# Issuing the first-use K-stack copies (hi and mid parts) from the scalar engine's DMA queue instead of the sync queue

A Trainium2 kernel in raw Bass, reviewed for correctness before it was run.

## The reference

~~~python
import numpy as np
import jax
import jax.numpy as jnp
def _softmax(x, axis=-1):
    return jax.nn.softmax(x, axis=axis)
def _gelu(x):
    return jax.nn.gelu(x, approximate=True)
def _silu(x):
    return jax.nn.silu(x)
def _sigmoid(x):
    return jax.nn.sigmoid(x)
def _layernorm(x, axis=-1, eps=1e-05):
    m = jnp.mean(x, axis=axis, keepdims=True)
    v = jnp.var(x, axis=axis, keepdims=True)
    return (x - m) / jnp.sqrt(v + eps)
def _scatter_add(tgt, idx, src, axis=0):
    return tgt.at[idx].add(src)
def _segment_sum(src, seg, n):
    return jax.ops.segment_sum(src, seg, n)
kernel_name = 'mk_seq_postln_d2_jaxref_r8_b075c5'
def setup_inputs(seed: int=0):
    np.random.seed(seed)
    _w = jnp.asarray
    def _L0_attn_setup():
        import jax, jax.numpy as jnp
        import numpy as np
        import math
        D_MODEL = 256
        NUM_HEAD = 16
        HEAD_DIM = D_MODEL // NUM_HEAD
        def _trunc_normal(key, shape, std):
            return jax.random.truncated_normal(key, -3.0, 3.0, shape, dtype=jnp.float32) * std
        key = jax.random.key(seed)
        kx, kp, ko = jax.random.split(key, 3)
        b, s = (4, 256)
        x = jax.random.normal(kx, (b, s, D_MODEL), dtype=jnp.float32)
        sigma_p = math.sqrt(2.0 / (D_MODEL + 3 * D_MODEL))
        w_project = _trunc_normal(kp, (3 * D_MODEL, D_MODEL), sigma_p)
        sigma_o = math.sqrt(2.0 / (D_MODEL + D_MODEL))
        w_out = _trunc_normal(ko, (D_MODEL, D_MODEL), sigma_o)
        return {'x': x, 'w_project': w_project, 'w_out': w_out}
    _L0_attn_in = _L0_attn_setup()
    def _L0_ffn_setup():
        import jax, jax.numpy as jnp
        import numpy as np
        HIDDEN = 256
        INTER = 704
        B, S = (2, 256)
        def _ternary(key, shape):
            return jax.random.randint(key, shape, -1, 2).astype(jnp.float32)
        key = jax.random.key(seed)
        ks = jax.random.split(key, 7)
        x = jax.random.normal(ks[0], (B, S, HIDDEN), dtype=jnp.float32)
        gate_w = _ternary(ks[1], (INTER, HIDDEN))
        up_w = _ternary(ks[2], (INTER, HIDDEN))
        down_w = _ternary(ks[3], (HIDDEN, INTER))
        gate_s = jax.random.uniform(ks[4], (INTER,), minval=0.01, maxval=0.1, dtype=jnp.float32)
        up_s = jax.random.uniform(ks[5], (INTER,), minval=0.01, maxval=0.1, dtype=jnp.float32)
        down_s = jax.random.uniform(ks[6], (HIDDEN,), minval=0.01, maxval=0.1, dtype=jnp.float32)
        return {'x': x, 'gate_w': gate_w, 'up_w': up_w, 'down_w': down_w, 'gate_s': gate_s, 'up_s': up_s, 'down_s': down_s}
    _L0_ffn_in = _L0_ffn_setup()
    def _L1_attn_setup():
        import jax, jax.numpy as jnp
        import numpy as np
        HIDDEN = 256
        HEADS = 16
        HEAD_DIM = HIDDEN // HEADS
        key = jax.random.key(seed)
        ks = jax.random.split(key, 9)
        B, S = (2, 256)
        x = jax.random.normal(ks[0], (B, S, HIDDEN), dtype=jnp.float32)
        scale = 1.0 / np.sqrt(HIDDEN)
        Wq = jax.random.normal(ks[1], (HIDDEN, HIDDEN), dtype=jnp.float32) * scale
        Wk = jax.random.normal(ks[2], (HIDDEN, HIDDEN), dtype=jnp.float32) * scale
        Wv = jax.random.normal(ks[3], (HIDDEN, HIDDEN), dtype=jnp.float32) * scale
        Wo = jax.random.normal(ks[4], (HIDDEN, HIDDEN), dtype=jnp.float32) * scale
        bq = jnp.zeros((HIDDEN,), dtype=jnp.float32)
        bk = jnp.zeros((HIDDEN,), dtype=jnp.float32)
        bv = jnp.zeros((HIDDEN,), dtype=jnp.float32)
        bo = jnp.zeros((HIDDEN,), dtype=jnp.float32)
        return {'x': x, 'Wq': Wq, 'bq': bq, 'Wk': Wk, 'bk': bk, 'Wv': Wv, 'bv': bv, 'Wo': Wo, 'bo': bo}
    _L1_attn_in = _L1_attn_setup()
    def _L1_ffn_setup():
        import jax, jax.numpy as jnp
        import numpy as np
        D_MODEL = 256
        D_EXPERT = 1024
        EPS = 1e-08
        def ternary_quant(w):
            scale = jnp.mean(jnp.abs(w)) + EPS
            q = jnp.clip(jnp.round(w / scale), -1.0, 1.0) * scale
            return w + jax.lax.stop_gradient(q - w)
        key = jax.random.key(seed)
        k_x, k_up, k_gate, k_down = jax.random.split(key, 4)
        std_in = 1.0 / np.sqrt(D_MODEL)
        std_exp = 1.0 / np.sqrt(D_EXPERT)
        return {'x': jax.random.normal(k_x, (4, 256, D_MODEL), dtype=jnp.float32), 'W_up': jax.random.normal(k_up, (D_EXPERT, D_MODEL), dtype=jnp.float32) * std_in, 'W_gate': jax.random.normal(k_gate, (D_EXPERT, D_MODEL), dtype=jnp.float32) * std_in, 'W_down': jax.random.normal(k_down, (D_MODEL, D_EXPERT), dtype=jnp.float32) * std_exp}
    _L1_ffn_in = _L1_ffn_setup()
    _d = {'L0_attn_x': _L0_attn_in['x'], 'L0_attn_w_project': _L0_attn_in['w_project'], 'L0_attn_w_out': _L0_attn_in['w_out'], 'L0_ffn_gate_w': _L0_ffn_in['gate_w'], 'L0_ffn_up_w': _L0_ffn_in['up_w'], 'L0_ffn_down_w': _L0_ffn_in['down_w'], 'L0_ffn_gate_s': _L0_ffn_in['gate_s'], 'L0_ffn_up_s': _L0_ffn_in['up_s'], 'L0_ffn_down_s': _L0_ffn_in['down_s'], 'L1_attn_Wq': _L1_attn_in['Wq'], 'L1_attn_bq': _L1_attn_in['bq'], 'L1_attn_Wk': _L1_attn_in['Wk'], 'L1_attn_bk': _L1_attn_in['bk'], 'L1_attn_Wv': _L1_attn_in['Wv'], 'L1_attn_bv': _L1_attn_in['bv'], 'L1_attn_Wo': _L1_attn_in['Wo'], 'L1_attn_bo': _L1_attn_in['bo'], 'L1_ffn_W_up': _L1_ffn_in['W_up'], 'L1_ffn_W_gate': _L1_ffn_in['W_gate'], 'L1_ffn_W_down': _L1_ffn_in['W_down']}
    _x0 = _d['L0_attn_x']
    _d['L0_attn_x'] = jax.random.normal(jax.random.fold_in(jax.random.key(seed), 1), (4, 256, 256), dtype=_x0.dtype)
    del _x0
    return _d
def reference(L0_attn_x, L0_attn_w_project, L0_attn_w_out, L0_ffn_gate_w, L0_ffn_up_w, L0_ffn_down_w, L0_ffn_gate_s, L0_ffn_up_s, L0_ffn_down_s, L1_attn_Wq, L1_attn_bq, L1_attn_Wk, L1_attn_bk, L1_attn_Wv, L1_attn_bv, L1_attn_Wo, L1_attn_bo, L1_ffn_W_up, L1_ffn_W_gate, L1_ffn_W_down):
    def _L0_attn_ref(x, w_project, w_out):
        import jax, jax.numpy as jnp
        import numpy as np
        import math
        D_MODEL = 256
        NUM_HEAD = 16
        HEAD_DIM = D_MODEL // NUM_HEAD
        def _trunc_normal(key, shape, std):
            return jax.random.truncated_normal(key, -3.0, 3.0, shape, dtype=jnp.float32) * std
        b, s, d = x.shape
        qkv = jnp.einsum('bsd,od->bso', x, w_project)
        qkv = qkv.reshape(b, s, 3, NUM_HEAD, HEAD_DIM)
        qkv = jnp.transpose(qkv, (2, 0, 3, 1, 4))
        q, k, v = (qkv[0], qkv[1], qkv[2])
        att = jnp.einsum('bhqd,bhkd->bhqk', q, k) / math.sqrt(HEAD_DIM)
        causal = jnp.triu(jnp.ones((s, s), dtype=bool), k=1)
        att = jnp.where(causal[None, None, :, :], jnp.float32(-1000000000.0), att)
        att = jax.nn.softmax(att, axis=-1)
        out = jnp.einsum('bhqk,bhkd->bhqd', att, v)
        out = jnp.transpose(out, (0, 2, 1, 3)).reshape(b, s, d)
        return jnp.einsum('bsd,od->bso', out, w_out)
    def _L0_ffn_ref(x, gate_w, up_w, down_w, gate_s, up_s, down_s):
        import jax, jax.numpy as jnp
        import numpy as np
        HIDDEN = 256
        INTER = 704
        B, S = (2, 256)
        def _ternary(key, shape):
            return jax.random.randint(key, shape, -1, 2).astype(jnp.float32)
        b, s, h = x.shape
        xf = x.reshape(b * s, h)
        g = jnp.einsum('th,ih->ti', xf, gate_w) * gate_s
        u = jnp.einsum('th,ih->ti', xf, up_w) * up_s
        hdn = jax.nn.silu(g) * u
        out = jnp.einsum('ti,hi->th', hdn, down_w) * down_s
        return out.reshape(b, s, -1)
    def _L1_attn_ref(x, Wq, bq, Wk, bk, Wv, bv, Wo, bo):
        import jax, jax.numpy as jnp
        import numpy as np
        HIDDEN = 256
        HEADS = 16
        HEAD_DIM = HIDDEN // HEADS
        B, S, H = x.shape
        nh, hd = (HEADS, HEAD_DIM)
        q = (x @ Wq.T + bq).reshape(B, S, nh, hd).transpose(0, 2, 1, 3)
        k = (x @ Wk.T + bk).reshape(B, S, nh, hd).transpose(0, 2, 1, 3)
        v = (x @ Wv.T + bv).reshape(B, S, nh, hd).transpose(0, 2, 1, 3)
        scores = jnp.einsum('bhqd,bhkd->bhqk', q, k) / np.sqrt(hd)
        causal = jnp.tril(jnp.ones((S, S), dtype=bool))
        scores = jnp.where(causal[None, None], scores, -jnp.inf)
        probs = jax.nn.softmax(scores, axis=-1)
        attn = jnp.einsum('bhqk,bhkd->bhqd', probs, v)
        y = attn.transpose(0, 2, 1, 3).reshape(B, S, H)
        return y @ Wo.T + bo
    def _L1_ffn_ref(x, W_up, W_gate, W_down):
        import jax, jax.numpy as jnp
        import numpy as np
        D_MODEL = 256
        D_EXPERT = 1024
        EPS = 1e-08
        def ternary_quant(w):
            scale = jnp.mean(jnp.abs(w)) + EPS
            q = jnp.clip(jnp.round(w / scale), -1.0, 1.0) * scale
            return w + jax.lax.stop_gradient(q - w)
        wu = ternary_quant(W_up)
        wg = ternary_quant(W_gate)
        wd = ternary_quant(W_down)
        up = jnp.einsum('bsd,ed->bse', x, wu)
        gate = jnp.einsum('bsd,ed->bse', x, wg)
        hidden = jax.nn.silu(up) * gate
        return jnp.einsum('bse,de->bsd', hidden, wd)
    x = L0_attn_x
    x = _layernorm(x + _L0_attn_ref(x, L0_attn_w_project, L0_attn_w_out), axis=-1)
    x = _layernorm(x + _L0_ffn_ref(x, L0_ffn_gate_w, L0_ffn_up_w, L0_ffn_down_w, L0_ffn_gate_s, L0_ffn_up_s, L0_ffn_down_s), axis=-1)
    x = _layernorm(x + _L1_attn_ref(x, L1_attn_Wq, L1_attn_bq, L1_attn_Wk, L1_attn_bk, L1_attn_Wv, L1_attn_bv, L1_attn_Wo, L1_attn_bo), axis=-1)
    x = _layernorm(x + _L1_ffn_ref(x, L1_ffn_W_up, L1_ffn_W_gate, L1_ffn_W_down), axis=-1)
    return x
_drawn_inputs = setup_inputs
def setup_inputs(seed=0):
    import zlib
    import numpy as np
    out = dict(_drawn_inputs(seed))
    spreads = {'L1_attn_bq': (0.0, 0.418),
     'L1_attn_bk': (0.0, 0.8),
     'L1_attn_bv': (0.0, 0.1),
     'L1_attn_bo': (0.0, 0.1)}
    factors = {}
    for name, (base, spread) in spreads.items():
        noise = np.random.default_rng([zlib.crc32(name.encode()), seed]).standard_normal(out[name].shape)
        drawn = base * np.exp(spread * noise) if base else spread * noise
        out[name] = jnp.asarray(drawn.astype(out[name].dtype))
    for name, factor in factors.items():
        out[name] = (out[name] * factor).astype(out[name].dtype)
    return out
~~~

## The kernel before

This version passed the check below.

Parts that the change does not touch are left out, as marked.

~~~python
from contextlib import ExitStack
import concourse.bass as bass
from concourse import mybir
fp32 = mybir.dt.float32
f32r = mybir.dt.float32r
bf16 = mybir.dt.bfloat16
ALU = mybir.AluOpType
ACT = mybir.ActivationFunctionType
NB, T, D = 4, 256, 256
H, HD = 16, 16
NS = 8
P = 128
KT = D // P
TT = T // P
INTER = 704
MT0 = -(-INTER // P)
EXPERT = 1024
MT1 = EXPERT // P
EPS = 1e-5
QEPS = 1e-8
SC = 1.0 / HD ** 0.5
NEG = -3.0e38
NGI = 4
Q_BLOCKS = (0, 0, 1, 0, 1, 2)
K_BLOCKS = (0, 1, 0, 2, 1, 0)
KP = len(Q_BLOCKS) * HD
PREP0 = 7
PREP1 = 4
TERN = 6
TENSOR_STEPS = """
# ... lines 31 to 45 left out
SCALAR_STEPS = """
    PREPA:000 XPARTS:000 PREPA:001 QK:000 PREPA:002 XPARTS:010 SPLIT:000 PREPA:003 QK:001 SPLIT:001 XPARTS:020 V:000
    PREP0:000 XPARTS:030 V:010 V:020 QK:010 SPLIT:010 QK:011 PREP0:001 SPLIT:011 QK:020 PREP0:002-3 SPLIT:020 QK:021
    MX:000 SPLIT:021 QK:030 ST:000-1 PREP0:004 SPLIT:030 QK:031 PREP0:005 PV:000 ST:002 SPLIT:031 ST:003-5 PV:001
    ST:006 PV:002 MX:010 PREP0:006 ST:007 ST:010 PV:003 ST:011 V:030 ST:012-3 YT:000 MX:020 PV:010 ST:014-5 PV:011
    ST:016 PV:012 ST:017 ST:020-1 PV:013 ST:022 MX:030 ST:023-4 PV:020 YT:010 PV:021 XT:000 ST:025-7 PV:022 ST:030
    GU:000 PV:023 ST:031 XT:010 ST:032 HI:000 ST:033 PV:030 ST:034 YT:020 ST:035 GU:001 PV:031 ST:036 HI:001 PV:032
    ST:037 GU:002 PV:033 HI:002 GU:010 HI:010 YT:030 XT:020 GU:011 PREP1:000-1 GU:012 PREP1:002 XT:100 PREP1:003
    HI:011-2 GU:020-1 HI:020-1 GU:022 QK:100 XT:030 HI:022 QK:101 SPLIT:100-1 XT:110 GU:030-1 HI:030 GU:032 HI:031
    QK:110 HI:032 QK:111 SPLIT:110 TERN:100 XT:120 V:100 SPLIT:111 MX:100 V:110 QK:120 ST:100 XT:130 SPLIT:120
    QK:121 ST:101-2 V:120 SPLIT:121 ST:103 PV:100 ST:104 PV:101 ST:105 QK:130-1 SPLIT:130 PV:102 ST:106-7 SPLIT:131
    TERN:106 PV:103 V:130 MX:110 YT:100 ST:110-4 PV:110-1 MX:120 ST:115-7 ST:120 PV:112 ST:121 PV:113 ST:122 XT:200
    ST:123 TERN:1012 PV:120 ST:124-5 PV:121 ST:126-7 YT:110 PV:122-3 MX:130 ST:130-2 YT:120 ST:133 XT:210 ST:134-5
# ... lines 59 to 62 left out
VECTOR_STEPS = """
# ... lines 64 to 75 left out
GPSIMD_STEPS = """
    SPLIT:000-1 PREP0:000 SPLIT:010 PREP0:001 SPLIT:011 PREP0:002-3 SPLIT:020-1 ST:000-1 PREP0:004 ST:002-3
    PREP0:005 ST:004-5 SPLIT:030 ST:006 PREP0:006 ST:007 ST:010-1 SPLIT:031 ST:012-7 ST:020-1 LN:000 ST:022-7 LN:010
    ST:030-1 HI:000 ST:032-7 HI:001-2 LN:020 LN:100 HI:010 PREP1:000-1 LN:030 HI:011-2 PREP1:002-3 HI:020-2
    SPLIT:100-1 LN:110 LN:120 HI:030-2 SPLIT:110-1 LN:130 TERN:102-3 SPLIT:120 ST:100-2 SPLIT:121 ST:103 TERN:104-5
    ST:104-5 SPLIT:130 ST:106-7 TERN:108-10 SPLIT:131 ST:110-4 TERN:1011 ST:115-7 LN:200 ST:120-7 TERN:1014-16
    LN:210 ST:130-2 TERN:1017 ST:133-5 LN:220 ST:136-7 HI:100-3 HI:110-2 LN:300 HI:113 LN:230 HI:120-3 HI:130-1
    LN:310 HI:132-3 LN:320 LN:330
"""
SYNC_STEPS = """
    QK:000 QK:001 SPLIT:000-1 PREPA:003 MINUS:000-2 SCALES:000 QK:010 SPLIT:010 PREP0:001 SPLIT:011 QK:011 QK:020
    MX:000 PREP0:003 SPLIT:020 QK:021 SPLIT:021 QK:030 MX:010 QK:031 SPLIT:030-1 MX:020 MX:030 PREP0:006 QK:100
    SPLIT:100-1 QK:101 PREP1:003 QK:110 SPLIT:110-1 MX:100 QK:111 SPLIT:120 QK:120 SPLIT:121 QK:121 TERN:105
    QK:130-1 SPLIT:130 MX:110 SPLIT:131 MX:120 TERN:1011 MX:130 LN:300 LN:310 LN:320 LN:330
"""
def steps(text):
    found = []
    for word in text.split():
        kind, at = word.split(":")
        first, _, last = at[2:].partition("-")
        found += [(kind, int(at[0]), int(at[1]), part) for part in range(int(first), int(last or first) + 1)]
    return found
def program(nc, x_nat, x_tr, a0, f0gu, f0dn, gs, us, ds_row, a1, bqk, brow, f1, out):
# ... lines 99 to 102 left out
    for kind in {q[0] for w in walked for q in w}:
        runs = [[q for q in w if q[0] == kind] for w in walked]
        run = max(runs, key=len) if kind in ("LN", "XT") else sorted({q for r in runs for q in r})
        assert all(r == [q for q in run if q in r] for r in runs), kind
        count.update({q: n + 1 for n, q in enumerate(run)})
    def nth(step, l=0, b=0, i=0):
        return count[(step, l, b, i)]
    st_steps = [q for q in order if q[0] == "ST"]
    of_residual = [q for q in dve_order if q[0] in ("O", "D", "LN")]
    assert all(q[1:3] == (2 * p[1] + (p[0] == "D"), p[2]) for p, q in zip(of_residual[::2], of_residual[1::2]))
    def ln_of(step, l, b):
        return nth("LN", 2 * l + (step == "D"), b)
    batches = [(l, b) for l in range(2) for b in range(NB)]
    def users(l, b):
        return [q for q in batches if q < (l, b) and q[1] % 3 == b % 3]
    ctx = ExitStack()
    with ctx:
        def sb(name, shape, dt=fp32):
            return ctx.enter_context(nc.sbuf_tensor(name, shape, dt))
        def sem(name):
            return ctx.enter_context(nc.semaphore(name))
# ... lines 124 to 145 left out
        ds_b = sb("ds_b", [P, D])
        part_of = [[sb(f"{name}_part{n}", [P, 2 * T], bf16) for n in range(3)] for name in "qk"]
        left = [sb(f"{name}_left", [P, 2 * T]) for name in "qk"]
        q_region = sb("q_region", [P, NB * NS, T], f32r)
        q_stacks = q_region[:, :, :].rearrange("p n t -> p (n t)").bitcast(bf16).rearrange("p (n h t) -> p n h t", n=NB, h=H)
        q_stack = [q_stacks[:, n, :, :] for n in range(NB)]
        k_stack = [sb(f"k_stack{n}", [P, H, T], bf16) for n in range(3)]
        v_aug = [sb(f"v_aug{n}", [P, TT, H, 2 * HD]) for n in range(3)]
        masked = sb("masked", [P, 2, T + P], bf16)
# ... lines 155 to 172 left out
        piece, junk, b_row = hf, th, th[1][0:1, :]
        def hidden(l, b, part, kt):
            if l == 0:
                at = MT0 * (2 * (b % 2) + part) + kt
                return q_region[:, at:at + 2, :]
            if b % 2 == 0 or part == 0:
                at = NS * (1 if b % 2 else (3, 0)[part]) + kt
                return q_region[:, at:at + 2, :]
            at = KT * EXPERT + kt % 4 * T
# ... lines 182 to 188 left out
        pairs = [ctx.enter_context(nc.psum_tensor(f"pair{n}", [P, 2, 512], fp32)) for n in range(4)]
# ... lines 190 to 195 left out
        q_stacked = [sem(f"q_stacked{n}") for n in range(NB)]
        k_stacked = [sem(f"k_stacked{n}") for n in range(3)]
        max_rows = sem("max_rows")
        stored = sem("stored")
# ... lines 200 to 217 left out
        gu_mm, d_mm = sem("gu_mm"), sem("d_mm")
        qk_hi = sem("qk_hi")
        qk_left = sem("qk_left")
        qk_mid = sem("qk_mid")
        qk_lo = sem("qk_lo")
        v_done = sem("v_done")
        max_taken = sem("max_taken")
# ... lines 225 to 246 left out
        pool_own = sem("pool_own")
        def last_reader(step, k):
            kind, l, b, i = step
            n = count[step]
            return {"QK": (qk_left, n), "V": (v_done, n), "MX": (maxT_done, n), "PV": (u_done, n),
                    "UT": (y_done, 2 * n - 1 + k), "YT": (yT_done, n), "XT": (xT_done, NB + n),
                    "O": (res_done, ln_of("O", l, b) if kind == "O" else 0),
                    "D": (res_done, ln_of("D", l, b) if kind == "D" else 0),
                    "S": (max_taken, 2 * n - 1 + k), "ST": (exp_done, n), "GU": (hf_done, n),
                    "TERN": (thresholds, i // TERN + 1)}[kind]
        SINGLE = {"S": 2, "D": 1, "QK": 1, "V": 1, "MX": 1, "PV": 1, "UT": 2, "YT": 1, "O": 1, "XT": 1, "TERN": 1}
        banks_of, before, held, taken = {}, {}, {}, {n: -8 + n for n in range(8)}
        for now, step in enumerate(order):
            kind, choices, mine = step[0], [], []
            if kind in ("ST", "GU"):
                choices = [(2, 3), (4, 5)] + ([(0, 1)] if kind == "GU" else [])
            elif kind in SINGLE and (kind != "TERN" or step[3] % TERN == 1):
                choices = [(n,) for n in (0, 1, 6, 7)]
            for k in range(SINGLE.get(kind, 1) if choices else 0):
                mine.append(min(choices, key=lambda c: max(taken[n] for n in c)))
                taken.update({n: now + 0.5 * k for n in mine[-1]})
            banks_of[step] = mine
            before[step] = [{held[n] for n in c if n in held} for c in mine]
            held.update({n: (step, k) for k, c in enumerate(mine) for n in c})
        def place(step, k=0):
            c = banks_of[step][k]
            return pairs[c[0] // 2] if len(c) == 2 else pairs[c[0] // 2][:, c[0] % 2, :]
        def first_keys(a):
            return a.rearrange("p (c t) -> p c t", t=P)[:, 0:3:2, :]
        def xcols(b):
            return slice(b * T, (b + 1) * T)
        raw_a = raw[:, :].rearrange("p (k n) -> p k n", k=KT)
        W0 = MT0 * P
        def part_of_gate_up(k):
            kt, part = k // 2, k % 2
            return slice(part * W0, (part + 1) * W0), slice((2 * kt + part) * W0, (2 * kt + part + 1) * W0)
        def ternary_piece(step_no):
            m, r = step_no // TERN, step_no % TERN - 2
            c = slice(512 * r, 512 * (r + 1))
# ... lines 286 to 288 left out
        def _(sp):
            for n, b in enumerate((0, None, 1, None)):
                c = slice(n * D, (n + 1) * D)
                sp.dma_start(raw_a[:, :, c], a0[:, :, c]).then_inc(a0_in[n], 16)
                if b is not None:
                    sp.dma_start(xT_raw[:, :, xcols(b)], x_tr[:, :, xcols(b)]).then_inc(xT_in[b], 16)
            for b in range(2, NB):
                sp.dma_start(xT_raw[:, :, xcols(b)], x_tr[:, :, xcols(b)]).then_inc(xT_in[b], 16)
            sp.dma_start(x[:, :, :], x_nat).then_inc(x_in, 16)
            sp.dma_start(gs_c[:, :], gs).then_inc(scales_in, 16)
            sp.dma_start(us_c[:, :], us).then_inc(scales_in, 16)
            sp.dma_start(ds_b[:, :], ds_row.partition_broadcast(P)).then_inc(scales_in, 16)
            sp.dma_start(qk_bias[:, :], bqk).then_inc(bias_in, 16)
            sp.dma_start(b_row[:, :], brow).then_inc(bias_in, 16)
            for step, l, b, i in sp_order:
                if step == "PREPA" and i == 3:
                    sp.wait_ge(wa0_lo, 4)
                    sp.dma_start(raw[:, 0:2 * W0], f0gu[:, 0, :]).then_inc(raw_in, 16)
                if step == "PREP0" and i == 1:
                    sp.wait_ge(w_lo, 2)
                    sp.dma_start(raw[:, 0:2 * W0], f0gu[:, 1, :]).then_inc(raw_in, 16)
                if step == "PREP0" and i == 3:
                    sp.wait_ge(w_lo, 4)
                    sp.dma_start(raw[:, 0:MT0 * D], f0dn).then_inc(raw_in, 16)
                if step == "PREP0" and i == PREP0 - 1:
                    sp.wait_ge(dn_scaled, 3)
                    sp.dma_start(raw[:, :], a1).then_inc(raw_in, 16)
                if step == "PREP1" and i == PREP1 - 1:
                    sp.wait_ge(w_lo, PREP0 + PREP1)
                    sp.dma_start(raw[:, :], f1[:, 0, :]).then_inc(raw_in, 16)
                if step == "TERN" and i in (TERN - 1, 2 * TERN - 1):
                    m = i // TERN
                    sp.wait_ge(tern_done, 4 * (m + 1))
                    sp.dma_start(raw[:, :], f1[:, m + 1, :]).then_inc(raw_in, 16)
                if step == "MINUS":
                    sp.wait_ge(consts, 1)
                    sp.dma_start(k_stack[i][KP:KP + 2, :, :].rearrange("p h t -> p (h t)"),
                                 minus_ones[:, :]).then_inc(minus_rows, 16)
                if step in ("QK", "SPLIT"):
                    n = (b - l) % NB
                    stack, stacked, blocks = ((q_stack[n], q_stacked[n], Q_BLOCKS),
                                              (k_stack[b % 3], k_stacked[b % 3], K_BLOCKS))[i]
                if step == "QK":
                    if i == 0 and l == 1 and b == 0:
                        sp.wait_ge(st_mm, nth("ST", 0, NB - 1, NS - 1))
                    if i == 0 and l == 1 and b > 0:
                        sp.wait_ge(d_mm, nth("D", 0, NB - 2 if b == 1 else NB - 1))
                    if i == 1 and users(l, b):
                        sp.wait_ge(st_mm, nth("ST", *users(l, b)[-1], NS - 1))
                    sp.wait_ge(qk_hi, nth("QK", l, b, i))
                    for r in range(len(blocks)):
                        if blocks[r] == 0:
                            sp.dma_start(stack[r:KP:len(blocks), :, :].rearrange("p h t -> p (h t)"),
                                         part_of[i][0][:, :]).then_inc(stacked, 16)
                if step == "SPLIT":
                    for n, done in ((1, qk_mid), (2, qk_lo)):
                        sp.wait_ge(done, nth("SPLIT", l, b, i))
                        for r in range(len(blocks)):
                            if blocks[r] == n:
                                sp.dma_start(stack[r:KP:len(blocks), :, :].rearrange("p h t -> p (h t)"),
                                             part_of[i][n][:, :]).then_inc(stacked, 16)
                if step == "SCALES":
                    sp.wait_ge(bias_split, 2)
                    sp.dma_start(b_parts[1:2, :].bitcast(fp32), b_lo[:, :].bitcast(fp32)).then_inc(bias_moved, 16)
                if step == "MX":
                    sp.wait_ge(maxT_done, nth("MX", l, b))
                    sp.dma_start(q_stack[(b - l) % NB][KP:KP + 2, :, :].rearrange("p h t -> p (h t)"),
                                 maxT[:, :]).then_inc(max_rows, 16)
                if step == "LN" and l == 3:
                    sp.wait_ge(ln_done, nth("LN", l, b))
                    sp.dma_start(out[:, TT * b:TT * (b + 1), :], x[:, TT * b:TT * (b + 1), :]).then_inc(stored, 16)
            sp.wait_ge(stored, 16 * NB)
        @block.tensor
        def _(pe):
            def take(step, k=0):
                for reader in sorted((last_reader(*q) for q in before[step][k]), key=lambda r: r[1]):
                    pe.wait_ge(*reader)
                return place(step, k)
            def three(o, w_hi, w_lo, m_hi, m_lo, first, last):
                nc.tensor.matmul(o, w_hi, m_hi, start=first, stop=False)
                nc.tensor.matmul(o, w_hi, m_lo, start=False, stop=False)
                return nc.tensor.matmul(o, w_lo, m_hi, start=False, stop=last)
            def tokens_by_features(o, a_hi, a_lo, base, cols, bias):
                for tt in range(TT):
                    tok = slice(base + tt * P, base + (tt + 1) * P)
                    oo = o[:, tt * D:(tt + 1) * D]
                    for kt in range(KT):
                        last = three(oo, a_hi[:, kt, tok], a_lo[:, kt, tok], wa_hi[:, kt, cols], wa_lo[:, kt, cols],
                                     kt == 0, kt == KT - 1 and bias is None)
                    if bias is not None:
                        last = nc.tensor.matmul(oo, ones_rows[:, :], b_parts[:, bias], start=False, stop=True)
                return last
            for step, l, b, i in order:
                key = (step, l, b, i)
                if step == "QK":
                    if l == 0:
                        pe.wait_ge(wa0_lo, i + 1)
                        pe.wait_ge(xT_done, b + 1)
                    else:
                        pe.wait_ge(w_lo, PREP0 + PREP1)
                        pe.wait_ge(xT_done, NB + nth("XT", 1, b))
# ... lines 390 to 396 left out
                if step == "V":
                    if l == 0:
                        pe.wait_ge(wa0_lo, 3)
                        pe.wait_ge(xT_done, b + 1)
                    else:
                        pe.wait_ge(w_lo, PREP0 + PREP1)
                        pe.wait_ge(bias_split, 2)
                        pe.wait_ge(bias_moved, 16)
                        pe.wait_ge(xT_done, NB + nth("XT", 1, b))
                    tokens_by_features(take(key), xT_hi, xT_lo, b * T, slice(2 * D, 3 * D),
                                       slice(0, D) if l else None).then_inc(v_mm, 1)
                if step == "S":
                    q, k = q_stack[(b - l) % NB], k_stack[b % 3]
                    if i == 0:
                        pe.wait_ge(q_stacked[(b - l) % NB], 96 * (l + 1))
                        pe.wait_ge(k_stacked[b % 3], 96 * (len(users(l, b)) + 1))
                    for j in range(2):
                        o, h = take(key, j), 2 * i + j
                        nc.tensor.matmul(o[:, 0:T], q[0:KP, h, P:T], k[0:KP, h, :], start=True, stop=True)
                        nc.tensor.matmul(o[:, T:T + P], q[0:KP, h, 0:P], k[0:KP, h, 0:P],
                                         start=True, stop=True).then_inc(s_mm, 1)
                if step == "MX":
# ... lines 419 to 425 left out
                if step == "ST":
                    q, k = q_stack[(b - l) % NB], k_stack[b % 3]
                    if i == 0:
                        pe.wait_ge(max_rows, 16 * nth("MX", l, b))
                        pe.wait_ge(minus_rows, 48)
                    o = take(key)
                    for j in range(2):
                        r, h = slice(0, KP + 2), 2 * i + j
                        nc.tensor.matmul(first_keys(o[:, j, 0:T + P]), k[r, h, 0:P],
                                         q[r, h, :].rearrange("p (c t) -> p c t", t=P), start=True, stop=True)
# ... lines 436 to 438 left out
                if step == "PV":
# ... lines 440 to 444 left out
                    for kt in range(TT):
                        for g in range(4):
# ... lines 447 to 449 left out
                            if kt == 0:
                                last = nc.tensor.matmul(oo.rearrange("p (c t) -> p c t", t=P), v, first_keys(pr[:, j, :]),
                                                        start=True, stop=False)
                            else:
                                last = nc.tensor.matmul(oo, v, pr[:, j, P:T], start=False, stop=True)
                    last.then_inc(pv_mm, 1)
# ... lines 456 to 471 left out
                if step == "O":
# ... lines 473 to 475 left out
                    tokens_by_features(take(key), yT_hi, yT_lo, 0, slice(3 * D, 4 * D),
                                       slice(D, 2 * D) if l else None).then_inc(o_mm, 1)
                if step == "XT":
                    pe.wait_ge(ln_done, nth("LN", l, b))
# ... lines 480 to 485 left out
                if step == "GU":
                    if i == 0:
                        pe.wait_ge(xT_done, NB + nth("XT", 2 * l, b))
                        if b == 0 and l == 0:
                            pe.wait_ge(w_lo, PREP0)
                            pe.wait_ge(w_hi, PREP0)
                        if b == 0 and l == 1:
                            pe.wait_ge(tern_done, 12)
                    o2 = take(key)
                    for part in range(2):
                        for a in range(2):
                            mt = 2 * i + a
                            o = o2[:, part, a * T:(a + 1) * T]
                            for kt in range(KT):
                                x_hi, x_lo = xT_hi[:, kt, xcols(b)], xT_lo[:, kt, xcols(b)]
                                if l == 0:
                                    c = ((kt * 2 + part) * MT0 + mt) * P
                                    last = three(o, gu_hi[:, c:c + P], gu_lo[:, c:c + P], x_hi, x_lo,
                                                 kt == 0, kt == KT - 1)
                                else:
                                    w = (gu_hi, gu_lo)[part]
                                    c = kt * EXPERT + mt * P
                                    nc.tensor.matmul(o, w[:, c:c + P], x_hi, start=(kt == 0), stop=False)
                                    last = nc.tensor.matmul(o, w[:, c:c + P], x_lo, start=False, stop=(kt == KT - 1))
                    last.then_inc(gu_mm, 1)
                if step == "D":
                    nmt = (MT0, MT1)[l]
                    pe.wait_ge(hl_done, nth("HI", l, b, nmt // 2 - 1))
                    o = take(key)
                    for tt in range(TT):
                        tok = slice(tt * P, (tt + 1) * P)
                        oo = o[:, tt * D:(tt + 1) * D]
                        for kt in range(nmt):
                            w = dn[:, kt * D:(kt + 1) * D]
                            h_hi, h_lo = (hidden(l, b, part, kt - kt % 2)[:, kt % 2, tok] for part in range(2))
                            if l == 0:
                                last = three(oo, h_hi, h_lo, w,
                                             dn[:, (MT0 + kt) * D:(MT0 + kt + 1) * D], kt == 0, kt == nmt - 1)
                            else:
                                nc.tensor.matmul(oo, h_hi, w, start=(kt == 0), stop=False)
                                last = nc.tensor.matmul(oo, h_lo, w, start=False, stop=(kt == nmt - 1))
                    last.then_inc(d_mm, 1)
                if step == "TERN" and i % TERN == 1:
                    m = i // TERN
                    pe.wait_ge(abs_done, 4 * (m + 1))
                    nc.tensor.matmul(take(key)[:, 0:4], ones[:, :], abs_sum[:, m, :],
                                     start=True, stop=True).then_inc(sum_mm, 1)
        @block.scalar
        def _(act):
            for step, l, b, i in act_order:
                key = (step, l, b, i)
                if step == "PREPA":
                    c = slice(i * D, (i + 1) * D)
                    act.wait_ge(a0_in[i], 16)
                    nc.scalar.activation(wa_hi[:, :, c], raw_a[:, :, c], ACT.Copy).then_inc(wa0_hi, 1)
                if step == "XPARTS":
                    act.wait_ge(xT_in[b], 16)
                    nc.scalar.activation(xT_hi[:, :, xcols(b)], xT_raw[:, :, xcols(b)], ACT.Copy).then_inc(xT_hi_done, 1)
                if step == "QK":
                    k_ = nth("QK", l, b, i)
                    if k_ > 2:
                        pl, pb = batches[batches.index((l, b)) - 1]
                        if i == 0:
                            act.wait_ge(q_stacked[(pb - pl) % NB], 96 * (pl + 1))
                        else:
                            act.wait_ge(k_stacked[pb % 3], 96 * (len(users(pl, pb)) + 1))
                    if l == 1 and b == 0:
                        act.wait_ge(bias_in, 32)
                    dst = part_of[i][0]
                    act.wait_ge(qk_mm, k_)
                    if l == 0:
                        last = nc.scalar.activation(dst[:, :], place(key)[:, :], ACT.Copy)
                    else:
                        for j in range(2):
                            last = nc.scalar.activation(dst[:, j * T:(j + 1) * T], place(key)[:, j * T:(j + 1) * T],
                                                        ACT.Identity, bias=qk_bias[:, 2 * i + j:2 * i + j + 1])
                    last.then_inc(qk_hi, 1)
                if step == "SPLIT":
                    act.wait_ge(qk_left, nth("SPLIT", l, b, i))
                    nc.scalar.activation(part_of[i][1][:, :], left[i][:, :], ACT.Copy).then_inc(qk_mid, 1)
                if step == "V":
                    act.wait_ge(v_mm, nth("V", l, b))
                    if users(l, b):
                        act.wait_ge(pv_mm, nth("PV", *users(l, b)[-1], NGI - 1))
                    nc.scalar.activation(v_aug[b % 3][:, :, :, 0:HD].rearrange("p t h d -> p (t h) d"),
                                         place(key)[:, :].rearrange("p (th d) -> p th d", d=HD),
                                         ACT.Copy).then_inc(v_done, 1)
                if step == "MX":
                    act.wait_ge(mx_mm, nth("MX", l, b))
                    if nth("MX", l, b) > 1:
                        act.wait_ge(max_rows, 16 * (nth("MX", l, b) - 1))
                    nc.scalar.activation(maxT[:, :], place(key)[0:2 * H, 0:T], ACT.Copy).then_inc(maxT_done, 1)
                if step == "ST":
                    n = nth("ST", l, b, i)
                    act.wait_ge(st_mm, n)
                    if n > 4:
                        _, pl, pb, ps = st_steps[n - 5]
                        act.wait_ge(pv_mm, nth("PV", pl, pb, ps // 2))
                    nc.scalar.activation(probs[(n - 1) % 4][:, :, :], place(key)[:, :, 0:T + P], ACT.Exp,
                                         scale=SC).then_inc(exp_done, 1)
                if step == "PV":
                    act.wait_ge(pv_mm, nth("PV", l, b, i))
                    if i == 0 and (l, b) != (0, 0):
                        act.wait_ge(ut_mm, 2 * nth("UT", *batches[batches.index((l, b)) - 1]))
                    nc.scalar.activation(u_sb[:, i, :], place(key)[:, 0:T], ACT.Copy).then_inc(u_done, 1)
                if step == "YT":
                    act.wait_ge(yt_mm, nth("YT", l, b))
                    nc.scalar.activation(yT_hi[:, :, :], place(key)[:, :].rearrange("p (k t) -> p k t", k=KT),
                                         ACT.Copy).then_inc(yT_hi_done, 1)
                if step == "XT":
                    act.wait_ge(xt_mm, nth("XT", l, b))
                    nc.scalar.activation(xT_hi[:, :, xcols(b)], place(key)[:, :].rearrange("p (k t) -> p k t", k=KT),
                                         ACT.Copy).then_inc(xT_hi_done, 1)
                if step == "GU":
                    n = nth("GU", l, b, i)
                    act.wait_ge(gu_mm, n)
                    if n > 2:
                        act.wait_ge(gated, n - 2)
                    g = place(key)[:, 0, :]
                    if l == 0:
                        if n == 1:
                            act.wait_ge(gains, 2)
                        for a in range(2):
                            mt = 2 * i + a
                            last = nc.scalar.activation(th[n % 2][:, a * T:(a + 1) * T], g[:, a * T:(a + 1) * T],
                                                        ACT.Tanh, scale=half_gs[:, mt:mt + 1])
                    else:
                        last = nc.scalar.activation(th[n % 2][:, :], g, ACT.Tanh, scale=half[:, 0:1])
                    last.then_inc(tanh_done, 1)
                if step == "HI":
                    n = nth("HI", l, b, i)
                    if i == 0 and b < 2:
                        act.wait_ge(st_mm, nth("ST", l, 1 + b, NS - 1))
                    if i == 0 and b >= 2:
                        act.wait_ge(d_mm, nth("D", l, b - 2))
                    act.wait_ge(hf_done, n)
                    nc.scalar.activation(hidden(l, b, 0, 2 * i),
                                         hf[n % 2][:, :].rearrange("p (a t) -> p a t", a=2), ACT.Copy).then_inc(hh_done, 1)
                if step == "PREP0":
                    if i < 4:
                        src, dst = part_of_gate_up(i)
                        act.wait_ge(raw_in, 16 * (i // 2 + 1))
                        nc.scalar.activation(gu_hi[:, dst], raw[:, src], ACT.Copy).then_inc(w_hi, 1)
                    else:
                        k_ = i - 4
                        act.wait_ge(dn_scaled, k_ + 1)
                        nc.scalar.activation(dn[:, k_ * 512:(k_ + 1) * 512], piece[i % 2][:, :], ACT.Copy).then_inc(w_hi, 1)
                if step == "PREP1":
# ... lines 634 to 637 left out
                    nc.scalar.activation(wa_hi[:, :, c], raw_a[:, :, c], ACT.Copy).then_inc(w_hi, 1)
                if step == "TERN" and i % TERN == 0:
                    m = i // TERN
                    act.wait_ge(raw_in, 16 * (5 + m))
                    if m == 0:
                        act.wait_ge(gated, nth("GU", 0, NB - 1, MT0 // 2 - 1))
                    for k_ in range(4):
                        if m or k_ > 1:
                            act.wait_ge(abs_done, 4 * m + k_ - 1)
                        nc.scalar.activation(junk[k_ % 2][:, :], raw[:, k_ * 512:(k_ + 1) * 512], ACT.Abs,
                                             accum_out=abs_sum[:, m, k_:k_ + 1]).then_inc(abs_done, 1)
        @block.vector
        def _(dve):
            links = [0]
            def link(ins):
                links[0] += 1
                ins.then_inc(dve_own, 1)
                dve.wait_ge(dve_own, links[0])
            def residual(step, l, b, gain_ap=None):
                n = ln_of(step, l, b)
                k_ = n % 2
                xb = x[:, TT * b:TT * (b + 1), :]
                o = place((step, l, b, 0))[:, :].rearrange("p (t d) -> p t d", t=TT)
                if gain_ap is None:
                    ins = nc.vector.tensor_tensor(res[k_][:, :, :], o, xb, ALU.add)
                else:
                    ins = nc.vector.scalar_tensor_tensor(res[k_][:, :, :], o, gain_ap, xb, ALU.mult, ALU.add)
                ins.then_inc(res_done, 1)
# ... lines 666 to 673 left out
            for step, l, b, i in dve_order:
# ... lines 675 to 695 left out
                if step == "QK":
                    k_ = nth("QK", l, b, i)
                    dve.wait_ge(qk_hi, k_)
                    if k_ > 2:
                        dve.wait_ge(qk_lo, k_ - 2)
                    src, first = place(key), part_of[i][0]
                    if l == 0:
                        last = nc.vector.tensor_tensor(left[i][:, :], src[:, :], first[:, :], ALU.subtract)
                    else:
                        for j in range(2):
                            c = slice(j * T, (j + 1) * T)
# ... lines 707 to 746 left out
                if step == "O":
                    dve.wait_ge(o_mm, nth("O", l, b))
                    if l == 0 and b == 0:
                        dve.wait_ge(x_in, 16)
                    residual("O", l, b)
                if step == "D":
                    dve.wait_ge(d_mm, nth("D", l, b))
                    residual("D", l, b, out_gain[:, 0:1] if l else None)
                if step == "LN":
                    n = nth("LN", l, b)
# ... lines 757 to 765 left out
                if step == "GU":
# ... lines 767 to 774 left out
                    nc.vector.tensor_tensor(hf[n % 2][:, :], hf[n % 2][:, :], o[:, 1, :], ALU.mult).then_inc(hf_done, 1)
                if step == "PREP0" and i >= 4:
                    k_ = i - 4
                    dve.wait_ge(raw_in, 16 * 3)
# ... lines 779 to 786 left out
                    ins.then_inc(dn_scaled, 1)
                if step == "TERN" and i % TERN == 1:
                    m = i // TERN
                    c = slice(m, m + 1)
# ... lines 791 to 798 left out
                    ins.then_inc(thresholds, 1)
                if step == "TERN" and i % TERN >= 2:
                    m, c, dst = ternary_piece(i)
                    n = 4 * m + i % TERN - 1
# ... lines 803 to 805 left out
        @block.gpsimd
        def _(pool):
            pool.memset(minus_ones[:, :], -1.0).then_inc(consts, 1)
            pool.memset(ones[:, :], 1.0).then_inc(consts, 1)
# ... lines 810 to 824 left out
            for step, l, b, i in pool_order:
                if step == "SPLIT":
                    pool.wait_ge(qk_mid, nth("SPLIT", l, b, i))
                    pool.tensor_tensor(part_of[i][2][:, :], left[i][:, :], part_of[i][1][:, :],
                                       ALU.subtract).then_inc(qk_lo, 1)
                if step == "ST":
                    n = nth("ST", l, b, i)
# ... lines 832 to 844 left out
                if step == "PREP0":
                    pool.wait_ge(w_hi, i + 1)
                    if i < 4:
                        src, dst = part_of_gate_up(i)
                        last = pool.tensor_tensor(gu_lo[:, dst], raw[:, src], gu_hi[:, dst].bitcast(fp32), ALU.subtract)
                    else:
                        k_ = i - 4
                        last = pool.tensor_tensor(dn[:, MT0 * D + k_ * 512:MT0 * D + (k_ + 1) * 512], piece[i % 2][:, :],
# ... lines 853 to 866 left out
_OUT = (NB, T, D)
def kernel(**inputs):
# ... lines 869 to 871 left out
    a = {k: np.asarray(v) for k, v in inputs.items()}
    def k_major(w):
        n, k = w.shape
        return np.ascontiguousarray(w.T.reshape(k // P, P, n).transpose(1, 0, 2))
    def by_stack(w):
        return w.reshape((2, NS, HD) + w.shape[1:]).swapaxes(1, 2).reshape(w.shape)
    def attention_weights(q, k, v, o):
        return np.concatenate([k_major(by_stack(q)), k_major(by_stack(k)), k_major(v), k_major(o)], axis=2)
    def by_partition(w, tiles):
        padded = np.zeros((tiles * P,) + w.shape[1:], w.dtype)
        padded[:w.shape[0]] = w
# ... lines 883 to 906 left out
    aps = [nc.dram_tensor(k, v.shape, fp32, kind="ExternalInput").ap() for k, v in arrays.items()]
    out = nc.dram_tensor("out", (P, NB * TT, D), fp32, kind="ExternalOutput").ap()
# ... lines 909 to 913 left out
~~~

## The change

The sync engine issues all twelve stacking copies of a batch, six for Q and six for K. For the three batches that are first to fill their K stack, the change moves five of the six K copies (three of the high part, two of the middle part) to the scalar engine. That engine produces those parts and can issue the copies as soon as its own activation has completed. The low part, produced on GpSimd, and all later batches stay on the sync queue, so the counts on `k_stacked` stay as they were.

~~~diff
--- before.py
+++ after.py
@@ -336,13 +336,13 @@
                     if i == 1 and users(l, b):
                         sp.wait_ge(st_mm, nth("ST", *users(l, b)[-1], NS - 1))
                     sp.wait_ge(qk_hi, nth("QK", l, b, i))
                     for r in range(len(blocks)):
-                        if blocks[r] == 0:
+                        if blocks[r] == 0 and (i == 0 or users(l, b)):
                             sp.dma_start(stack[r:KP:len(blocks), :, :].rearrange("p h t -> p (h t)"),
                                          part_of[i][0][:, :]).then_inc(stacked, 16)
                 if step == "SPLIT":
-                    for n, done in ((1, qk_mid), (2, qk_lo)):
+                    for n, done in ((1, qk_mid), (2, qk_lo))[i if not users(l, b) else 0:]:
                         sp.wait_ge(done, nth("SPLIT", l, b, i))
                         for r in range(len(blocks)):
                             if blocks[r] == n:
                                 sp.dma_start(stack[r:KP:len(blocks), :, :].rearrange("p h t -> p (h t)"),
@@ -531,8 +531,13 @@
                     nc.tensor.matmul(take(key)[:, 0:4], ones[:, :], abs_sum[:, m, :],
                                      start=True, stop=True).then_inc(sum_mm, 1)
         @block.scalar
         def _(act):
+            def stack_k(l, b, part):
+                for r in range(len(K_BLOCKS)):
+                    if K_BLOCKS[r] == part:
+                        act.dma_start(k_stack[b % 3][r:KP:len(K_BLOCKS), :, :].rearrange("p h t -> p (h t)"),
+                                      part_of[1][part][:, :]).then_inc(k_stacked[b % 3], 16)
             for step, l, b, i in act_order:
                 key = (step, l, b, i)
                 if step == "PREPA":
                     c = slice(i * D, (i + 1) * D)
@@ -559,11 +564,17 @@
                         for j in range(2):
                             last = nc.scalar.activation(dst[:, j * T:(j + 1) * T], place(key)[:, j * T:(j + 1) * T],
                                                         ACT.Identity, bias=qk_bias[:, 2 * i + j:2 * i + j + 1])
                     last.then_inc(qk_hi, 1)
+                    if i == 1 and not users(l, b):
+                        act.wait_ge(qk_hi, k_)
+                        stack_k(l, b, 0)
                 if step == "SPLIT":
                     act.wait_ge(qk_left, nth("SPLIT", l, b, i))
                     nc.scalar.activation(part_of[i][1][:, :], left[i][:, :], ACT.Copy).then_inc(qk_mid, 1)
+                    if i == 1 and not users(l, b):
+                        act.wait_ge(qk_mid, nth("SPLIT", l, b, i))
+                        stack_k(l, b, 1)
                 if step == "V":
                     act.wait_ge(v_mm, nth("V", l, b))
                     if users(l, b):
                         act.wait_ge(pv_mm, nth("PV", *users(l, b)[-1], NGI - 1))
~~~

## The check

The check is the build for the chip, then a run in the instruction-level simulator with its race detector on. The run must end, and the outputs must be finite and agree with the reference within bounds. The ways it can end:

A. it passes
B. a data race: two accesses to the same memory (SBUF, PSUM or DRAM) that nothing orders, a PSUM bank conflict among them
C. a semaphore race: a wait that different increments can meet, or an increment or clear that is not ordered with a wait and can change what the wait sees
D. deadlock or hang: instructions wait on each other for ever, whether the build finds the cycle, the simulator stops, or the run times out
E. NaN or inf turns up in an output or on the way
F. wrong values: finite, but they differ from the reference by more than the check allows
G. a read of memory that was never written or still holds another tile's data, or an access out of bounds
H. the build refuses the kernel: no space, an operand or instruction that the hardware rules do not allow, or a check of the builder such as low-precision accumulation
I. the chip stops the program with an error

## The review, before the run

**Which batches move.** `users(l, b)` is empty only for (0,0), (0,1) and (0,2). (0,3) has (0,0) as an earlier user, and every l=1 batch has at least one. The moved copies therefore always write a K stack that no earlier batch has read. That is why `stack_k` can omit `sp.wait_ge(st_mm, ...)`, which SP also skips for these batches.

**Copy count on `k_stacked`.** `K_BLOCKS = (0, 1, 0, 2, 1, 0)` puts part 0 at r=0,2,5, part 1 at r=1,4 and part 2 at r=3.
- First use: ACT issues 3 + 2 copies. SP issues none in QK for i=1. In SPLIT the slice `[i if not users(l, b) else 0:]` becomes `[1:]`, leaving only `(2, qk_lo)` and its one copy. The total is 6 × 16 = 96, with no block doubled or missing.
- For i=0 the slice is `[0:]`, so Q still gets all six.
- Later batches: slice `[0:]` and `users` true, so SP issues all six.

**Semaphore shared by two queues.** ACT and SP now both increment `k_stacked[b % 3]`. Both waits, `pe.wait_ge(k_stacked[b % 3], 96 * ...)` and ACT's own in QK, ask for the whole 96, so no subset of copies can satisfy them. The Trainium skill's DMA page warns about intermediate counts when DMAs share a semaphore; none is used here. The second round on slot 0, for (0,3), is issued by SP after `st_mm` of ST(0,0,7) and `qk_hi` of QK:031. Both follow the 96 waits in PE and ACT. Slots 1 and 2 are refilled only in l=1.

**Read after write of the parts.** An ACT activation followed by an ACT DMA is not safe by program order alone. The change adds `act.wait_ge(qk_hi, k_)` and `act.wait_ge(qk_mid, nth("SPLIT", l, b, i))`. Only ACT increments these semaphores, once per step, in the sorted order that `count` uses and the assert enforces. QK:001, 011 and 021 are counts 2, 4 and 6, so each wait covers its own write.

**Reuse of `part_of[1]`.** The next batch's QK i=1 on ACT waits for 96 on the previous `k_stacked` before overwriting part 0. ACT's SPLIT write of part 1 comes later in the same stream. GpSimd's write of part 2 follows that through `qk_mid`. For (0,3), ACT waits on `k_stacked[2]`, which includes the two-queue copies of (0,2). Closed.

**Deadlock.** The new ACT waits depend only on activations ACT has just issued. Its existing wait on `k_stacked` needs SP's low copy. That copy needs `qk_lo` from GpSimd, which needs `qk_mid`, already incremented earlier in ACT's stream. SP still passes QK:001 by waiting on `qk_hi`, now with nothing to issue. No cycle.

**Write against write in `k_stack`.** ACT's part 0 and 1 copies may be in flight beside SP's part 2 copy. Their partitions are r mod 6, so they are disjoint: r=3 against 0, 2, 5, 1, 4. The minus rows are at 96 and 97. These copies were not awaited between each other before either. The remaining risk is a detector that compares bounding ranges and treats one queue as ordered.

**Legality and values.** Destination and source patterns are the same as before: 16 × 4096 and 128 × 512 bf16 elements. There is no cast or transpose, and the DMA page lists ACT as a hardware DGE issuer like SP. Block indices and parts match the old loop, so the numerics do not change. PSUM placement and `last_reader` are unaffected.

**Least trusted place.** `k_stacked` and the interleaved partitions of `k_stack`, now written from two queues at once. The full 96 and the disjoint rows close both.

A 0.91, B 0.04, C 0.02, D 0.01, E 0.002, F 0.005, G 0.005, H 0.007, I 0.001.

Forecast: A.

## The result

The version passed the check. It also gave the right result on a Trainium2 chip.

## An earlier try

An earlier version of this change deadlocked:

~~~text
DeadlockException: Deadlock detected!
simulate(): machine quiescent with 45 timeline(s) still parked — deadlock:
  core 0 I-123: parked on SemWait { wait: SyncWait { sync_type: semaphore, id: 157, ant_name: Some("maxT_done"), wait_mode: sem_ge_imm, wait_value: Some(2), wait_reg: None }, receive_overhead_ns: 0 }
  core 0 I-3013: parked on SemWait { wait: SyncWait { sync_type: semaphore, id: 141, ant_name: Some("st_mm"), wait_mode: sem_ge_imm, wait_value: Some(8), wait_reg: None }, receive_overhead_ns: 4 }
  core 0 I-3810: parked on SemWait { wait: SyncWait { sync_type: semaphore, id: 139, ant_name: Some("s_mm"), wait_mode: sem_ge_imm, wait_value: Some(30), wait_reg: None }, receive_overhead_ns: 11 }
  core 0 I-4819: parked on SemWait { wait: SyncWait { sync_type: semaphore, id: 158, ant_name: Some("exp_done"), wait_mode: sem_ge_imm, wait_value: Some(3), wait_reg: None }, receive_overhead_ns: 35 }
  core 0 I-4821: parked on DeviceAcquire { device: Engine { engine: Pool, component: WAIT_STAGE }, role: OTHER, parts: DeviceParts { mask: 65535, mode: 0 } }
[cut]
~~~

From that version to this one:

~~~diff
--- before.py
+++ after.py
@@ -327,25 +327,27 @@
                 if step in ("QK", "SPLIT"):
                     n = (b - l) % NB
                     stack, stacked, blocks = ((q_stack[n], q_stacked[n], Q_BLOCKS),
                                               (k_stack[b % 3], k_stacked[b % 3], K_BLOCKS))[i]
                 if step == "QK":
                     if i == 0 and l == 1 and b == 0:
                         sp.wait_ge(st_mm, nth("ST", 0, NB - 1, NS - 1))
                     if i == 0 and l == 1 and b > 0:
                         sp.wait_ge(d_mm, nth("D", 0, NB - 2 if b == 1 else NB - 1))
+                    if i == 1 and users(l, b):
+                        sp.wait_ge(st_mm, nth("ST", *users(l, b)[-1], NS - 1))
                     sp.wait_ge(qk_hi, nth("QK", l, b, i))
                     for r in range(len(blocks)):
-                        if blocks[r] == 0 and i == 0:
+                        if blocks[r] == 0 and (i == 0 or users(l, b)):
                             sp.dma_start(stack[r:KP:len(blocks), :, :].rearrange("p h t -> p (h t)"),
                                          part_of[i][0][:, :]).then_inc(stacked, 16)
                 if step == "SPLIT":
-                    for n, done in ((1, qk_mid), (2, qk_lo))[i:]:
+                    for n, done in ((1, qk_mid), (2, qk_lo))[i if not users(l, b) else 0:]:
                         sp.wait_ge(done, nth("SPLIT", l, b, i))
                         for r in range(len(blocks)):
                             if blocks[r] == n:
                                 sp.dma_start(stack[r:KP:len(blocks), :, :].rearrange("p h t -> p (h t)"),
                                              part_of[i][n][:, :]).then_inc(stacked, 16)
                 if step == "SCALES":
                     sp.wait_ge(bias_split, 2)
                     sp.dma_start(b_parts[1:2, :].bitcast(fp32), b_lo[:, :].bitcast(fp32)).then_inc(bias_moved, 16)
                 if step == "MX":
@@ -557,27 +559,25 @@
                     dst = part_of[i][0]
                     act.wait_ge(qk_mm, k_)
                     if l == 0:
                         last = nc.scalar.activation(dst[:, :], place(key)[:, :], ACT.Copy)
                     else:
                         for j in range(2):
                             last = nc.scalar.activation(dst[:, j * T:(j + 1) * T], place(key)[:, j * T:(j + 1) * T],
                                                         ACT.Identity, bias=qk_bias[:, 2 * i + j:2 * i + j + 1])
                     last.then_inc(qk_hi, 1)
-                    if i == 1:
-                        if users(l, b):
-                            act.wait_ge(st_mm, nth("ST", *users(l, b)[-1], NS - 1))
+                    if i == 1 and not users(l, b):
                         act.wait_ge(qk_hi, k_)
                         stack_k(l, b, 0)
                 if step == "SPLIT":
                     act.wait_ge(qk_left, nth("SPLIT", l, b, i))
                     nc.scalar.activation(part_of[i][1][:, :], left[i][:, :], ACT.Copy).then_inc(qk_mid, 1)
-                    if i == 1:
+                    if i == 1 and not users(l, b):
                         act.wait_ge(qk_mid, nth("SPLIT", l, b, i))
                         stack_k(l, b, 1)
                 if step == "V":
                     act.wait_ge(v_mm, nth("V", l, b))
                     if users(l, b):
                         act.wait_ge(pv_mm, nth("PV", *users(l, b)[-1], NGI - 1))
                     nc.scalar.activation(v_aug[b % 3][:, :, :, 0:HD].rearrange("p t h d -> p (t h) d"),
                                          place(key)[:, :].rearrange("p (th d) -> p th d", d=HD),
                                          ACT.Copy).then_inc(v_done, 1)
~~~

## Which parts matter

Each of these was run through the same check:

- the change without its part at lines 563 to 563 (from `if step == "SPLIT":`) of the kernel before: deadlocked ("DeadlockException: Deadlock detected! / simulate(): machine quiescent with 25 timeline(s) still parked — deadlock: /   core 0 I-2993: parked on SemWait { wait: SyncWait { sync_type: semaphore, id: 116, ant_name: Some("k_stacked0"), wait_mode: sem_ge_imm, wait_value: Some(96), wait_reg: None }, receive_overhead_ns: 4 }")
- the change without its part at lines 566 to 566 (from `if step == "V":`) of the kernel before: deadlocked ("DeadlockException: Deadlock detected! / simulate(): machine quiescent with 25 timeline(s) still parked — deadlock: /   core 0 I-2994: parked on SemWait { wait: SyncWait { sync_type: semaphore, id: 116, ant_name: Some("k_stacked0"), wait_mode: sem_ge_imm, wait_value: Some(96), wait_reg: None }, receive_overhead_ns: 4 }")

## Why

**The restriction to first uses decides it.** The earlier try moved the high and middle K copies to ACT for every batch. For a refilled slot it also put `act.wait_ge(st_mm, nth("ST", *users(l, b)[-1], NS - 1))` on ACT.

The first refill is (0,3). Its last user is (0,0), so the wait asks for `st_mm` ≥ 8, the value in the log. In `SCALAR_STEPS` the order is `QK:030 ST:000-1 PREP0:004 SPLIT:030 QK:031 PREP0:005 PV:000 ST:002`. At `QK:031` ACT has issued two exponentials, and the third, `ST:002`, stands behind the wait.

On PE an ST step may take only `[(2, 3), (4, 5)]`, and `last_reader` frees such a pair on `(exp_done, n)`. With two pairs, the fifth ST needs `exp_done` ≥ 3. PE can therefore issue at most four STs, and `st_mm` cannot pass 4. ACT waits for the eighth ST, which waits for exponentials that come later in ACT's own stream.

The log also shows a wait on `exp_done` for 3 and one on `maxT_done` for 2. ACT's `MX:010` stands behind `QK:031` too. PE's step list is left out, so its exact stopping point rests on the bank rule.

This version keeps that wait on SP. ACT takes only batches where `not users(l, b)`, and those have no earlier reader to await. Its two new waits, `act.wait_ge(qk_hi, k_)` and `act.wait_ge(qk_mid, nth("SPLIT", l, b, i))`, name activations already issued on ACT.

**The count of 96.** In `K_BLOCKS = (0, 1, 0, 2, 1, 0)` part 0 appears three times, part 1 twice and part 2 once. On a first use ACT issues 3 + 2 copies. SP's slice `[i if not users(l, b) else 0:]` becomes `[1:]` and leaves one, so 6 × 16 = 96.

The left-out runs confirm that the waits need both of ACT's blocks:
- Without the block after `qk_hi`, three copies remain, or 48.
- Without the block after `qk_mid`, four remain, or 64.

Both runs deadlock on `k_stacked0` at 96. PE's S step and ACT's `QK:011` both ask for that value, and the log does not say which of the two is I-2993 or I-2994.

The opposite slip is to leave SP's copies in place as well. The count would then pass 96, and 96 could be reached with a block still missing (not run).

**A semaphore fed by two queues.** Every printed wait on `k_stacked` asks for a multiple of the whole 96. SP starts slot 0's second round after `st_mm` ≥ 8, which follows PE's first wait. It also waits for the `qk_hi` of `QK:031`, which follows ACT's wait in `QK:011`.

**Data written and then copied by one engine.** The DMA page of the Trainium skill has the issuing sequencer do the waiting for a DMA. The waits on `qk_hi` and `qk_mid` are what tie each copy to a finished activation. Removing only those waits was not run; a race would be expected.

**Reuse of `part_of[1]`.** ACT's next QK with i=1 waits for the previous batch's full `k_stacked` before it overwrites part 0. Part 1 follows in ACT's own stream, and GpSimd's part 2 follows `qk_mid`.

**SP's order.** SP's remaining low copies still come in time. `SPLIT:011` stands before `MX:000` on SP, and ACT needs it at `QK:021`, before its own `MX:000`. `SPLIT:021` stands after `MX:000` but before `MX:010` on SP, and ACT needs it at `QK:031`, after its own `MX:000`.

**Not settled.** Neither SP-side edit was left out alone, and no run shows whether the change saves time.

## On a chip

The chip run gave the right result, but it shows one set of DMA timings. The DMA page of the Trainium skill says that DMAs from ACT and SP share 16 engines and finish in no fixed order, so safety on other timings rests on the code: PE waits for the full 96 at a batch's first S step, ACT waits for it before it overwrites `part_of[1]`, and the copies write disjoint rows.

## The review in hindsight

The forecast was right. Two steps decided it. One found that `users(l, b)` is empty only for (0,0), (0,1) and (0,2). The other counted 3 + 2 copies on ACT and 1 on SP to 96, and the left-out runs show that the waits need both of ACT's blocks.

The deadlock paragraph was thinner than its conclusion. Its argument "The new ACT waits depend only on activations ACT has just issued" is correct, and it is what separates this version from the deadlocked try. For SP, however, it named only QK:001 and the low copy's need for `qk_lo`. It did not place SP's remaining low copies against the other waits in SP's list, such as `MX:000`, which stands before `SPLIT:021`, and `MX:010`, which stands after it. Setting `SYNC_STEPS` beside `SCALAR_STEPS` shows no cycle through ACT's `MX` steps for (0,1) and (0,2).

It also explained the `not users(l, b)` guard only as making the reuse wait unnecessary. The guard also keeps that wait out of ACT's stream, where `QK:031` stands ahead of `ST:002`.

## What to carry to other kernels

When DMA issue moves to an engine that also computes, check every wait that moves with it against the work standing later in that engine's stream. A buffer-reuse wait that is harmless on a DMA-only queue can close a cycle on an engine whose later results free the banks that the awaited reader needs. When the copies of one buffer are split over two queues, count the increments per queue and per case against the full value that the readers wait for.
